# A change to a kernel

A Trainium2 kernel in raw Bass. Each change is traced through the code before it is run; then its result is given, and at the end why.

## The inputs

From the reference program:

~~~python
kernel_name = 'mk_decoder_preln_d1_seqx_r4_662c4c'
~~~

The reference program's inputs, by name, type and shape:

~~~text
x: float32 [8, 512, 512]
ctx_512: float32 [8, 1601, 128]
L0_xattn_Wq: float32 [512, 512]
L0_xattn_Wkv_expand: float32 [1024, 128]
L0_xattn_Wout: float32 [512, 512]
L0_ffn_w_gate: float32 [2048, 512]
L0_ffn_w_up: float32 [2048, 512]
L0_ffn_w_down: float32 [512, 2048]
~~~

## The kernel

This version passes the check below. Parts that the changes do not touch are left out, as marked.

~~~python
from contextlib import ExitStack
import concourse.bass as bass
from concourse import mybir
from concourse.alu_op_type import AluOpType as ALU
F32 = mybir.dt.float32
F32R = mybir.dt.float32r
I32 = mybir.dt.int32
BF16 = mybir.dt.bfloat16
FP8 = mybir.dt.float8e4
ACT = mybir.ActivationFunctionType
AX_X = mybir.AxisListType.X
P = 128
EPS = 1e-5
EXPONENT = 0x7F800000
TINY = 2.0 ** -100
BLOCK = 32
MASKED = -(2.0 ** 126)
ACT_SHIFT = 2.0 ** 4
ACT_MAX = 7.5 * 2.0 ** -6
W_ROUND = 1.5 * 2.0 ** 22
W_MAX = 6.0
INTER_LAG = 3
RING = 4
def psum_plan(T, OC):
    plan = {s: [] for s in ("T", "O", "A", "B", "C0", "C1")}
    for a in range(2):
# ... lines 27 to 40 left out
    for oc in range(OC):
        plan["TO"[oc % 2]] += [("q", oc), ("k", oc), ("outT", oc)]
        for qt in range(T):
# ... lines 44 to 60 left out
def decoder_layer(nc, x, ctx_t, wq_t, wkv_t, wo_t, w_gate, w_up, w_down, out):
    B, N, D = x.shape
    L = ctx_t.shape[1]
    I = w_gate.shape[0]
    T = N // P
    C = D // P
    OC = C
    H = 16
    HD = D // H
    IC = I // P
    HALF = P // 2
    PAIR = 2 * HD
    SCALE = float(HD) ** -0.5
    CH = 512
    WT = w_gate.shape[0] // P
# ... lines 76 to 79 left out
    with es:
        def sb(name, shape, dt=F32):
            return es.enter_context(nc.sbuf_tensor(name, shape, dt))
        def sem(name):
            return es.enter_context(nc.semaphore(name))
# ... lines 85 to 90 left out
        ident = sb("ident", [P, P])
        ident_b = sb("ident_b", [P, P], BF16)
        causal_b = sb("causal_b", [P, P], BF16)
        parity = sb("parity", [P, H])
        minus_half = sb("minus_half", [P, 1])
        x_in = sb("x_in", [P, T, D])
        ctx_in = sb("ctx_in", [P, N])
        ctx_hl = sb("ctx_hl", [P, 2, N], F32R)
        x_res = sb("x_res", [P, T, D])
        xn = sb("xn", [P, T, D])
        out_n = xn
        stats = sb("stats", [P, 3 * T, 6])
        moments = sb("moments", [P, 3 * T, 2])
        var_eps = sb("var_eps", [P, 3 * T])
        rstd = sb("rstd", [P, 3 * T])
        blockdiag = sb("blockdiag", [P, 2, C, 4 * HALF])
        mx1 = sb("mx1", [P, 2, H])
        sum1 = sb("sum1", [P, 2, H])
        rcp1 = sb("rcp1", [P, 2, H])
        nmx2 = sb("nmx2", [P, OC * T, 4])
        sum2 = sb("sum2", [P, OC * T, 4])
        rcp2 = sb("rcp2", [P, OC * T, 4])
        recip_t = sb("recip_t", [P, 2, N])
        recip_x = sb("recip_x", [P, 2, P])
        def phase(*wanted):
            with ExitStack() as room:
                return [room.enter_context(nc.sbuf_tensor(name, shape, dt)) for name, shape, dt in wanted]
        v_own, x_t, s1, p1, pt1, tmp1, o1_t = phase(
            ("v_own", [P, T, D], F32),
            ("x_t", [P, 2, D], F32),
            ("s1", [P, 2, 1024], F32),
            ("p1", [P, 2, 1024], F32),
            ("pt1", [P, 2, 1024], F32),
            ("tmp1", [P, 2, D], F32),
            ("o1_t", [P, 2, D], F32))
        q_st, k_st, p2, q_hl, x_t2, k_hl, pt2, v_sb = phase(
            ("q_st", [3 * HD, 2, 4, N], F32R),
            ("k_st", [3 * HD, 2, 4, N], F32R),
            ("p2", [P, 4, N], F32),
            ("q_hl", [P, 2, N], F32R),
            ("x_t2", [P, 2, C, N], F32R),
            ("k_hl", [P, 2, N], F32R),
            ("pt2", [P, 4, N], F32),
            ("v_sb", [P, T, D], F32))
        inter, scaled, silu, q8, iq, iq_t, xq, xq_t, top, scale6, rscale = phase(
            ("inter", [P, RING, CH], F32),
            ("scaled", [P, RING + 1, CH], F32),
            ("silu", [P, 2, CH], F32),
            ("q8", [P, RING + 2, CH], FP8),
            ("iq", [P, RING, CH], BF16),
            ("iq_t", [P, RING, CH], BF16),
            ("xq", [P, 2, D], BF16),
            ("xq_t", [P, 2, D], BF16),
            ("top", [P, RING + 1, CH // BLOCK], F32),
            ("scale6", [P, RING + 2, CH // BLOCK], F32),
            ("rscale", [P, RING + 1, CH // BLOCK], F32))
        w_raw, w_y, w_pow, w_sum, w_clip, w_q, w_top, w_s, w_r = phase(
            ("w_raw", [P, 2, 3, D], F32), ("w_y", [P, 2, 3, D], F32), ("w_pow", [P, 3, D], F32),
            ("w_sum", [P, 3, D], F32), ("w_clip", [P, 2, 3, D], F32), ("w_q", [P, 2, 3, D], BF16),
            ("w_top", [P, 2, 3 * D // BLOCK], F32), ("w_s", [P, 2, 3 * D // BLOCK], F32),
            ("w_r", [P, 2, 3 * D // BLOCK], F32))
        wq_raw, wkv_raw = phase(("wq_raw", [P, C, D], F32), ("wkv_raw", [P, 2 * D], F32))
        psum = es.enter_context(nc.psum_tensor("psum", [P, 8, 512], F32))
        SLOT = {"T": psum[:, 0:1], "O": psum[:, 1:2], "A": psum[:, 2:4], "B": psum[:, 4:6],
                "C0": psum[:, 6:7], "C1": psum[:, 7:8]}
        filled = {s: sem(f"filled_{s}") for s in SLOT}
        freed = {s: sem(f"freed_{s}") for s in SLOT}
        def where(label):
            return SLOT[slot_of[label][0]]
        def until_free(pe, label):
            s, k = slot_of[label]
            if k:
                pe.wait_ge(freed[s], k)
        def fill_done(ins, label):
            ins.then_inc(filled[slot_of[label][0]], 1)
        def until_filled(eng, label):
            s, k = slot_of[label]
            eng.wait_ge(filled[s], k + 1)
        def until_freed(eng, label):
            s, k = slot_of[label]
            eng.wait_ge(freed[s], k + 1)
        def free(ins, label):
            ins.then_inc(freed[slot_of[label][0]], 1)
        consts_done = sem("consts_done")
        pool_chain = sem("pool_chain")
        s_load = sem("s_load")
        x_loaded, ctx_loaded = sem("x_loaded"), sem("ctx_loaded")
        signals = (
            "var_ready",
            "rstd_ready",
            "dve_chain",
            "ctx_high", "ctx_ready",
            "xn1_ready", "own_ready", "s1_ready", "p1_ready", "rcp1_ready", "x1_ready",
            "xn2_ready", "xt2_high", "xt2_ready",
            "qk_high", "stacked0", "stacked1",
            "nmx_ready", "p2_ready", "values_done", "rx_ready",
            "scale_x", "q8x_ready", "xq_ready",
            "silu_ready", "scales_ready", "scaled_ready", "q8_ready", "iq_ready",
            "out_ready", "stored")
        S = {name: sem(name) for name in signals}
        per_batch = list(S.values()) + list(filled.values()) + list(freed.values()) + [x_loaded, ctx_loaded]
        def next_round():
            nc.all_engine_barrier()
            nc.gpsimd.dma_reset()
            for s in per_batch:
                nc.gpsimd.sem_clear(s)
            nc.all_engine_barrier()
        x_dram = x.rearrange("b (t p e) d -> b e p t d", t=T, e=2)
        out_dram = out.rearrange("b (t p e) d -> b e p t d", t=T, e=2)
        wq_loaded, wkv_loaded, wo_loaded, w_high = (sem(n) for n in ("wq_loaded", "wkv_loaded", "wo_loaded", "w_high"))
        with nc.Block() as block:
            @block.sync
            def _(sp):
                sp.dma_start(wq_raw[:], wq_t.rearrange("(c p) n -> p c n", p=P)).then_inc(wq_loaded, 16)
                sp.dma_start(wkv_raw[:], wkv_t).then_inc(wkv_loaded, 16)
                sp.dma_start(wo_sb[:], wo_t.rearrange("(c p) n -> p c n", p=P)).then_inc(wo_loaded, 16)
                for e in range(2):
                    sp.dma_start(x_in[e * HALF:(e + 1) * HALF], x_dram[0, e]).then_inc(wo_loaded, 16)
                sp.dma_start(ctx_in[:], ctx_t[0]).then_inc(wo_loaded, 16)
                sp.wait_ge(wo_loaded, 64)
            @block.scalar
            def _(act):
                act.wait_ge(wq_loaded, 16)
                act.copy(wq_hl[:, 0], wq_raw[:]).then_inc(w_high, 1)
                act.wait_ge(wkv_loaded, 16)
                act.copy(wkv_hl[:, 0], wkv_raw[:]).then_inc(w_high, 1)
            @block.vector
            def _(dve):
                dve.memset(blockdiag[:], 0.0).then_inc(consts_done, 1)
                dve.wait_ge(w_high, 1)
                dve.tensor_tensor(wq_hl[:, 1], wq_raw[:], wq_hl[:, 0].bitcast(F32), ALU.subtract).then_inc(consts_done, 1)
                dve.wait_ge(w_high, 2)
                dve.tensor_tensor(wkv_hl[:, 1], wkv_raw[:], wkv_hl[:, 0].bitcast(F32),
                                  ALU.subtract).then_inc(consts_done, 1)
            @block.gpsimd
            def _(pool):
                n = [0]
                def link(ins):
                    n[0] += 1
                    ins.then_inc(pool_chain, 1)
                    pool.wait_ge(pool_chain, n[0])
                link(pool.memset(minus_half[:], -0.5))
                for one in (ident, ident_b):
                    link(pool.memset(one[:], 0.0))
                    link(pool.affine_select(out=one[:], in_=one[:], compare_op=ALU.not_equal, fill=1.0,
                                            base=0, pattern=[[-1, P]], channel_multiplier=1))
                link(pool.memset(causal_b[:], 0.0))
                for e in range(2):
                    half = causal_b[e * HALF:(e + 1) * HALF]
                    link(pool.affine_select(out=half, in_=half, compare_op=ALU.is_ge, fill=MASKED, base=e,
                                            pattern=[[-1, P]], channel_multiplier=2))
                link(pool.memset(parity[:], 0.0))
                for e in range(2):
                    link(pool.memset(parity[e * HALF:(e + 1) * HALF, e:H:2], 1.0))
        NB = 3 * D // BLOCK
# ... lines 246 to 251 left out
        def load_weights(eng, k, j):
            eng.dma_start(w_raw[:, j, 0, :], wg_dram[k, j]).then_inc(wl[j], 16)
            eng.dma_start(w_raw[:, j, 1, :], wu_dram[k, j]).then_inc(wl[j], 16)
            eng.dma_start(w_raw[:, j, 2, :].rearrange("p (r c) -> p r c", r=4), wd_dram[k, j]).then_inc(wl[j], 16)
        def flat(ap):
            return ap.rearrange("p a b -> p (a b)")
        def by_block(ap):
            return flat(ap).rearrange("p (n k) -> p n k", k=BLOCK)
        def spread(ap):
            return ap.unsqueeze(2).to_broadcast([P, NB, BLOCK])
        with nc.Fori(0, WT // 2) as k:
            with nc.Block() as block:
                @block.sync
                def _(sp):
                    for j in range(2):
                        load_weights(sp, k, j)
                @block.gpsimd
                def _(pool):
                    for j in range(2):
                        pool.wait_ge(wr_ready, j + 1)
                        pool.tensor_tensor(by_block(w_y[:, j]), by_block(w_raw[:, j]), spread(w_r[:, j]),
                                           ALU.mult).then_inc(wy_ready, 1)
                    for j in range(2):
                        pool.wait_ge(wclip_ready, j + 1)
                        pool.tensor_tensor(by_block(w_q[:, j]), by_block(w_clip[:, j]), spread(w_s[:, j]),
                                           ALU.mult).then_inc(wq_ready, 1)
                @block.vector
                def _(dve):
                    n = [0]
                    def link(ins):
                        n[0] += 1
                        ins.then_inc(w_chain, 1)
                        dve.wait_ge(w_chain, n[0])
                    def scales(j):
                        dve.wait_ge(wl[j], 48)
                        link(dve.tensor_reduce(w_top[:, j], by_block(w_raw[:, j]), AX_X, ALU.max,
                                               apply_absolute_value=True))
                        bits = w_top[:, j].bitcast(I32)
                        link(dve.tensor_scalar(bits, bits, EXPONENT, None, ALU.bitwise_and))
                        link(dve.tensor_scalar(w_s[:, j], w_top[:, j], TINY, 0.25, ALU.max, ALU.mult))
                        dve.reciprocal(w_r[:, j], w_s[:, j]).then_inc(wr_ready, 1)
                    def rounded(j):
                        y = flat(w_y[:, j])
                        dve.wait_ge(wy_ready, j + 1)
                        link(dve.tensor_scalar(flat(w_pow[:]).bitcast(I32), y.bitcast(I32), EXPONENT, None,
                                               ALU.bitwise_and))
                        link(dve.tensor_scalar(flat(w_pow[:]), flat(w_pow[:]), 1.0, W_ROUND, ALU.max, ALU.mult))
                        link(dve.tensor_tensor(flat(w_sum[:]), y, flat(w_pow[:]), ALU.add))
                        link(dve.tensor_tensor(y, flat(w_sum[:]), flat(w_pow[:]), ALU.subtract))
                        dve.tensor_scalar(flat(w_clip[:, j]), y, W_MAX, -W_MAX, ALU.min,
                                          ALU.max).then_inc(wclip_ready, 1)
                    scales(0)
                    scales(1)
                    rounded(0)
                    rounded(1)
                @block.tensor
                def _(pe):
                    for j in range(2):
                        pe.wait_ge(wq_ready, j + 1)
                        for m in range(3):
                            dst = psum[:, 3 * j + m, 0:256].bitcast(BF16)
                            for c in range(4):
                                last = pe.transpose(dst[:, c * P:(c + 1) * P], w_q[:, j, m, c * P:(c + 1) * P],
                                                    ident_b[:])
                            last.then_inc(w_turned, 1)
                @block.scalar
                def _(act):
                    for j in range(2):
                        for m, w in enumerate((wg_sb, wu_sb)):
                            act.wait_ge(w_turned, 3 * j + m + 1)
                            src = psum[:, 3 * j + m, 0:256].bitcast(BF16).rearrange("p (c o) -> p c o", c=4)
                            act.copy(w[:, :, bass.ts(k * 2 + j, P)], src).then_inc(w_stored, 1)
                        act.wait_ge(w_turned, 3 * j + 3)
                        act.copy(wd_sb[:, k * 2 + j, :], psum[:, 3 * j + 2, 0:256].bitcast(BF16)).then_inc(w_stored, 1)
            nc.all_engine_barrier()
            for s in (*wl, w_chain, wy_ready, wr_ready, wclip_ready, wq_ready, w_turned, w_stored):
# ... lines 328 to 331 left out
        def until_values(eng, u):
            oc, qt = units[u]
            if qt == T - 1:
                until_filled(eng, ("outT", oc))
            else:
                eng.wait_ge(S["values_done"], (T - 1) * oc + qt + 1)
        with nc.Fori(0, B) as b:
            with nc.Block() as block:
                @block.sync
                def _(sp):
                    sp.wait_ge(S["x1_ready"], T)
                    for e in range(2):
                        rows = slice(e * HALF, (e + 1) * HALF)
                        sp.dma_start(x_in[rows], x_dram[(b + 1) % B, e]).then_inc(x_loaded, 16)
                    sp.dma_start(ctx_in[:], ctx_t[(b + 1) % B]).then_inc(ctx_loaded, 16)
                    for t in range(T):
                        sp.wait_ge(S["out_ready"], t + 1)
                        for e in range(2):
                            rows = slice(e * HALF, (e + 1) * HALF)
                            sp.dma_start(out_dram[b, e, :, t, :], x_res[rows, t, :]).then_inc(S["stored"], 16)
                    sp.wait_ge(S["stored"], 2 * 16 * T)
                    sp.wait_ge(x_loaded, 32)
                    sp.wait_ge(ctx_loaded, 16)
                @block.gpsimd
                def _(pool):
                    def power(k):
                        pool.wait_ge(S["var_ready"], k + 1)
                        pool.tensor_tensor(rstd[:, k:k + 1], var_eps[:, k:k + 1], minus_half[:],
                                           ALU.pow).then_inc(S["rstd_ready"], 1)
                    def own_values(t):
                        pool.wait_ge(S["xn1_ready"], t + 1)
                        pool.tensor_tensor(v_own[:, t, :].rearrange("p (h d) -> p h d", h=H),
                                           xn[:, t, :].rearrange("p (h d) -> p h d", h=H),
                                           parity[:].unsqueeze(2).to_broadcast([P, H, HD]),
                                           ALU.mult).then_inc(S["own_ready"], 1)
                    def add1(t):
                        until_freed(pool, ("out1T", t))
                        pool.tensor_tensor(x_res[:, t, :], tmp1[:, t % 2, :], x_in[:, t, :],
                                           ALU.add).then_inc(S["x1_ready"], 1)
                    for t in range(T):
                        power(t)
                        own_values(t)
                    for t in range(T):
                        add1(t)
                        power(T + t)
                    for oc in range(OC):
                        if oc >= 2:
                            until_filled(pool, ("scores2", oc - 2, T - 1, 1))
                        for what in "qk":
                            until_freed(pool, (what, oc))
                        for pr in range(2):
                            for hl, st, order in ((q_hl, q_st, (0, 0, 1)), (k_hl, k_st, (0, 1, 0))):
                                for hh in (2 * pr, 2 * pr + 1):
                                    for g, part in enumerate(order):
                                        pool.dma_start(st[g * HD:(g + 1) * HD, oc % 2, hh, :],
                                                       hl[hh * HD:(hh + 1) * HD, part, :]).then_inc(
                                                           S[f"stacked{pr}"], 16)
                    for pr in range(2):
                        pool.wait_ge(S[f"stacked{pr}"], 12 * 16 * OC)
                    def by_scales(dst, src, scales, signal):
                        pool.tensor_tensor(dst.rearrange("p (n k) -> p n k", k=BLOCK),
                                           src.rearrange("p (n k) -> p n k", k=BLOCK),
                                           scales.unsqueeze(2).to_broadcast([P, CH // BLOCK, BLOCK]),
                                           ALU.mult).then_inc(S[signal], 1)
                    def scale_back_x(t):
                        pool.wait_ge(S["q8x_ready"], t + 1)
                        if t >= 2:
                            until_filled(pool, ("xqT", t - 2))
                        by_scales(xq[:, t % 2, :], q8[:, RING + t % 2, :], scale6[:, RING + t % 2, :], "xq_ready")
                    def scale_inter(i):
                        pool.wait_ge(S["scales_ready"], i + 1)
                        if i >= RING:
                            pool.wait_ge(S["q8_ready"], i - RING + 1)
                        by_scales(scaled[:, i % RING, :], inter[:, i % RING, :], rscale[:, i % RING, :],
                                  "scaled_ready")
                    def scale_back(i):
                        pool.wait_ge(S["q8_ready"], i + 1)
                        if i >= RING:
                            until_filled(pool, ("interT", i - RING))
                        by_scales(iq[:, i % RING, :], q8[:, i % RING, :], scale6[:, i % RING, :], "iq_ready")
# ... lines 412 to 423 left out
                def _(dve):
                    n = [0]
                    def link(ins):
                        n[0] += 1
                        ins.then_inc(S["dve_chain"], 1)
                        dve.wait_ge(S["dve_chain"], n[0])
                    def moments_of(src, k):
                        link(dve.bn_stats(stats[:, k, :], src))
                        link(dve.bn_aggr(moments[:, k, :], stats[:, k, :]))
                        dve.tensor_scalar(var_eps[:, k:k + 1], moments[:, k, 1:2], EPS, None,
                                          ALU.add).then_inc(S["var_ready"], 1)
                    def normalise(src, dst, k):
                        dve.wait_ge(S["rstd_ready"], k + 1)
                        return dve.tensor_scalar(dst, src, moments[:, k, 0:1], rstd[:, k:k + 1],
                                                 ALU.subtract, ALU.mult)
# ... lines 439 to 441 left out
                    dve.tensor_tensor(ctx_hl[:, 1, :], ctx_in[:], ctx_hl[:, 0, :].bitcast(F32),
                                      ALU.subtract).then_inc(S["ctx_ready"], 1)
                    for t in range(T):
                        normalise(x_in[:, t, :], xn[:, t, :], t).then_inc(S["xn1_ready"], 1)
                    def shift1(t):
                        sc = where(("scores1", t)).rearrange("p a (h k) -> p (a h) k", k=HALF)
                        until_filled(dve, ("scores1", t))
                        link(dve.tensor_reduce(mx1[:, t % 2, :], sc, AX_X, ALU.max))
                        if t >= 2:
                            dve.wait_ge(S["p1_ready"], t - 1)
                        free(dve.tensor_tensor(s1[:, t % 2, :].rearrange("p (h k) -> p h k", h=H), sc,
                                               mx1[:, t % 2, :].unsqueeze(2).to_broadcast([P, H, HALF]),
                                               ALU.subtract), ("scores1", t))
                    def sums1(t):
                        dve.wait_ge(S["p1_ready"], t + 1)
                        link(dve.tensor_reduce(sum1[:, t % 2, :], p1[:, t % 2, :].rearrange("p (h k) -> p h k", h=H),
                                               AX_X, ALU.add))
                        link(dve.reciprocal(rcp1[:, t % 2, :], sum1[:, t % 2, :]))
                        dve.tensor_tensor(rcp1[:, t % 2, :], rcp1[:, t % 2, :], parity[:],
                                          ALU.mult).then_inc(S["rcp1_ready"], 1)
                    def scale1(t):
                        label = ("out1T", t)
                        until_filled(dve, label)
                        dve.wait_ge(S["rcp1_ready"], t + 1)
                        if t >= 2:
                            dve.wait_ge(S["x1_ready"], t - 1)
                        free(dve.tensor_tensor(tmp1[:, t % 2, :].rearrange("p (h d) -> p h d", h=H),
                                          where(label)[:, 0, :].rearrange("p (h d) -> p h d", h=H),
                                          rcp1[:, t % 2, :].unsqueeze(2).to_broadcast([P, H, HD]),
                                          ALU.mult), label)
                    def low_xt2(t):
                        dve.wait_ge(S["xt2_high"], t + 1)
                        cols = slice(t * P, (t + 1) * P)
                        free(dve.tensor_tensor(x_t2[:, 1, :, cols],
                                               where(("xT2", t))[:, 0, :].rearrange("p (c k) -> p c k", c=C),
                                               x_t2[:, 0, :, cols].bitcast(F32), ALU.subtract), ("xT2", t))
                    def normalise2(t):
                        normalise(x_res[:, t, :], xn[:, t, :], T + t).then_inc(S["xn2_ready"], 1)
                    for s in range(T + 4):
# ... lines 481 to 486 left out
                        if 3 <= s <= T + 2:
                            dve.wait_ge(S["x1_ready"], s - 2)
                            moments_of(x_res[:, s - 3, :], T + s - 3)
                        if 4 <= s:
                            normalise2(s - 4)
                        if 5 <= s:
                            low_xt2(s - 5)
                    low_xt2(T - 1)
                    def low_qk(oc):
                        for j, (what, hl, scale) in enumerate((("q", q_hl, SCALE), ("k", k_hl, 1.0))):
                            dve.wait_ge(S["qk_high"], 2 * oc + j + 1)
                            free(dve.scalar_tensor_tensor(out=hl[:, 1, :], in0=where((what, oc))[:, 0, :],
                                                          scalar=scale, in1=hl[:, 0, :].bitcast(F32),
                                                          op0=ALU.mult, op1=ALU.subtract), (what, oc))
                    def maxima(u):
                        oc, qt = units[u]
                        for pr in range(2):
                            until_filled(dve, ("scores2", oc, qt, pr))
                            dve.tensor_reduce(nmx2[:, u, 2 * pr:2 * pr + 2],
                                              where(("scores2", oc, qt, pr))[:, :, 0:(qt + 1) * P], AX_X, ALU.max,
                                              negate=True).then_inc(S["nmx_ready"], 1)
                    def take_probs(u):
                        oc, qt = units[u]
# ... lines 510 to 516 left out
                    def recips(u):
# ... lines 518 to 523 left out
                        dve.tensor_copy(recip_x[:, u % 2, :].rearrange("p (h d) -> p h d", h=4),
                                        rcp2[:, u, :].unsqueeze(2).to_broadcast([P, 4, HD])).then_inc(S["rx_ready"], 1)
                    def take_out(oc):
                        until_filled(dve, ("outT", oc))
                        until_freed(dve, ("recipT", oc, T - 1))
                        free(dve.tensor_tensor(out_n[:, oc, :], where(("outT", oc))[:, 0, :],
                                               recip_t[:, oc % 2, :], ALU.mult), ("outT", oc))
# ... lines 531 to 548 left out
                    def in_blocks(ap):
                        return ap.rearrange("p (n k) -> p n k", k=BLOCK)
                    def scales_of(src, r, waits=()):
# ... lines 552 to 557 left out
                        link(dve.tensor_scalar(scale6[:, r, :], top[:, r % (RING + 1), :], TINY, ACT_SHIFT, ALU.max,
                                               ALU.mult))
                    def clip(dst, src):
                        return dve.tensor_scalar(dst, src, ACT_MAX, -ACT_MAX, ALU.min, ALU.max, saturate=False)
                    def quantise_x(t):
# ... lines 563 to 586 left out
                    def round_inter(i):
                        dve.wait_ge(S["scaled_ready"], i + 1)
                        clip(q8[:, i % RING, :], scaled[:, i % RING, :]).then_inc(S["q8_ready"], 1)
                    def take_down(t):
                        label = ("down", t)
                        until_filled(dve, label)
                        dve.tensor_tensor(x_res[:, t, :], where(label)[:, 0, :], x_res[:, t, :],
                                          ALU.add).then_inc(S["out_ready"], 1)
                    quantise_x(0)
                    quantise_x(1)
# ... lines 597 to 607 left out
                def _(act):
                    act.copy(ctx_hl[:, 0, :], ctx_in[:]).then_inc(S["ctx_high"], 1)
                    def take_x1(t):
                        label = ("xT1", t)
# ... lines 612 to 614 left out
                        turned = where(label)[:, 0, :].rearrange("p (c k) -> p c k", c=C)
                        act.copy(x_t[:, t % 2, :], where(label)[:, 0, :])
                        for hh in range(4):
                            rows = slice(hh * HD, (hh + 1) * HD)
                            e = hh % 2
                            last = act.copy(blockdiag[rows, t % 2, :, hh * HALF:(hh + 1) * HALF],
                                            turned[rows, :, e * HALF:(e + 1) * HALF])
                        free(last, label)
                    def exp1(t):
                        until_freed(act, ("scores1", t))
                        if t >= 2:
                            until_filled(act, ("probsT1", t - 2, 1))
                            act.wait_ge(S["rcp1_ready"], t - 1)
                        act.activation(p1[:, t % 2, :], s1[:, t % 2, :], ACT.Exp,
                                       scale=SCALE).then_inc(S["p1_ready"], 1)
                    def take_pt1(t):
                        for h in range(2):
                            label = ("probsT1", t, h)
                            until_filled(act, label)
                            if t >= 2:
                                until_filled(act, ("out1", t - 2))
                            free(act.copy(pt1[:, t % 2, h * 512:(h + 1) * 512], where(label)[:, 0, :]), label)
                    def take_o1(t):
                        label = ("out1", t)
                        until_filled(act, label)
                        if t >= 2:
                            until_filled(act, ("out1T", t - 2))
                        free(act.copy(o1_t[:, t % 2, :], where(label)[:, 0, :]), label)
# ... lines 643 to 654 left out
                    for t in range(T):
                        label = ("xT2", t)
                        until_filled(act, label)
                        act.copy(x_t2[:, 0, :, t * P:(t + 1) * P],
                                 where(label)[:, 0, :].rearrange("p (c k) -> p c k", c=C)).then_inc(S["xt2_high"], 1)
                    def high_qk(oc):
                        for what, hl, scale in (("q", q_hl, SCALE), ("k", k_hl, 1.0)):
                            until_filled(act, (what, oc))
                            if oc:
                                for pr in range(2):
                                    act.wait_ge(S[f"stacked{pr}"], 12 * 16 * oc)
                            act.mul(hl[:, 0, :], where((what, oc))[:, 0, :], scale).then_inc(S["qk_high"], 1)
                    def exps(u):
                        oc, qt = units[u]
                        m = (qt + 1) * P
                        for hh in range(4):
                            act.wait_ge(S["nmx_ready"], 2 * u + hh // 2 + 1)
                            if u:
                                until_filled(act, ("probsT2", *units[u - 1], hh))
                            label = ("scores2", oc, qt, hh // 2)
                            ins = act.activation(p2[:, hh, 0:m], where(label)[:, hh % 2, 0:m], ACT.Exp,
                                                 bias=nmx2[:, u, hh:hh + 1], accum_out=sum2[:, u, hh:hh + 1])
                            if hh % 2:
                                free(ins, label)
                            else:
                                ins.then_inc(S["p2_ready"], 1)
                    def take_recip(u):
                        oc, qt = units[u]
                        label = ("recipT", oc, qt)
                        until_filled(act, label)
                        if oc >= 2 and qt == 0:
                            until_freed(act, ("outT", oc - 2))
                        free(act.copy(recip_t[:, oc % 2, qt * P:(qt + 1) * P], where(label)[:, 0, 0:P]), label)
# ... lines 688 to 695 left out
                    def take_xq(t):
                        label = ("xqT", t)
                        until_filled(act, label)
                        if t >= 2:
                            until_filled(act, ("gateup", 4 * (t - 2) + 3))
                        free(act.copy(xq_t[:, t % 2], where(label)[:, 0, 0:256].bitcast(BF16)), label)
                    def silus(i):
                        label = ("gateup", i)
                        until_filled(act, label)
                        if i >= 2:
                            until_freed(act, ("gateup", i - 2))
                        act.activation(silu[:, i % 2, :], where(label)[:, 0, :], ACT.Silu).then_inc(S["silu_ready"], 1)
                    def take_inter(i):
                        label = ("interT", i)
                        until_filled(act, label)
                        free(act.copy(iq_t[:, i % RING, :], where(label)[:, 0, 0:256].bitcast(BF16)), label)
                    for i in range(len(chunks) + INTER_LAG):
                        if i < len(chunks):
                            if i % 4 == 0:
                                take_xq(i // 4)
                            silus(i)
                        if i >= INTER_LAG:
                            take_inter(i - INTER_LAG)
                @block.tensor
                def _(pe):
                    def three(dst, pairs):
                        terms = [(w[i], x[j]) for i, j in ((0, 0), (0, 1), (1, 0)) for w, x in pairs]
                        for n, (w, x) in enumerate(terms):
                            last = pe.matmul(dst, w, x, start=(n == 0), stop=(n == len(terms) - 1))
                        return last
                    def turn_x1(t):
                        label = ("xT1", t)
                        until_free(pe, label)
                        pe.wait_ge(S["xn1_ready"], t + 1)
                        for c in range(C):
                            last = pe.transpose(where(label)[:, 0, c * P:(c + 1) * P],
                                                xn[:, t, c * P:(c + 1) * P], ident[:])
                        fill_done(last, label)
                    def values_of_ctx(a):
                        for j in range(2):
                            cols = slice((2 * a + j) * P, (2 * a + j + 1) * P)
                            last = three(where(("v", a))[:, j, :],
                                         [([ctx_hl[:, i, cols] for i in range(2)],
                                           [wkv_hl[:, i, D:2 * D] for i in range(2)])])
                        fill_done(last, ("v", a))
                    def score1(t):
                        label = ("scores1", t)
                        until_free(pe, label)
                        until_freed(pe, ("xT1", t))
                        for c in range(C):
                            last = pe.matmul(where(label)[:, c // 2, (c % 2) * 256:(c % 2 + 1) * 256],
                                             x_t[:, t % 2, c * P:(c + 1) * P], blockdiag[:, t % 2, c, :],
                                             start=True, stop=True)
                        fill_done(last, label)
                    def turn_p1(t):
                        pe.wait_ge(S["p1_ready"], t + 1)
                        for h in range(2):
                            label = ("probsT1", t, h)
                            until_free(pe, label)
                            for j in range(4):
                                at = h * 512 + j * P
                                last = pe.transpose(where(label)[:, 0, j * P:(j + 1) * P],
                                                    p1[:, t % 2, at:at + P], ident[:])
                            fill_done(last, label)
                    def values1(t):
                        label = ("out1", t)
                        until_free(pe, label)
                        pe.wait_ge(S["own_ready"], t + 1)
                        for j in range(H // 2):
                            if j % 4 == 0:
                                until_freed(pe, ("probsT1", t, j // 4))
                            rows = slice(j % 2 * PAIR, (j % 2 + 1) * PAIR)
                            last = pe.matmul(where(label)[rows, 0, j // 2 * P:(j // 2 + 1) * P],
                                             v_own[:, t, j * PAIR:(j + 1) * PAIR],
                                             pt1[:, t % 2, j * P:(j + 1) * P], start=True, stop=True)
                        fill_done(last, label)
# ... lines 772 to 803 left out
                    def project(oc):
                        cols = slice(oc * P, (oc + 1) * P)
                        until_free(pe, ("q", oc))
                        fill_done(three(where(("q", oc))[:, 0, :],
                                        [([wq_hl[:, i, c, cols] for i in range(2)],
                                          [x_t2[:, i, c, :] for i in range(2)]) for c in range(C)]), ("q", oc))
                        until_free(pe, ("k", oc))
                        fill_done(three(where(("k", oc))[:, 0, :],
                                        [([wkv_hl[:, i, cols] for i in range(2)],
                                          [ctx_hl[:, i, :] for i in range(2)])]), ("k", oc))
                    def score2(u):
                        oc, qt = units[u]
                        m = (qt + 1) * P
                        for pr in range(2):
                            if qt == 0:
                                pe.wait_ge(S[f"stacked{pr}"], 12 * 16 * (oc + 1))
                            label = ("scores2", oc, qt, pr)
                            until_free(pe, label)
                            for j in range(2):
                                hh = 2 * pr + j
                                pe.matmul(where(label)[:, j, 0:m], q_st[:, oc % 2, hh, qt * P:(qt + 1) * P],
                                          k_st[:, oc % 2, hh, 0:m], start=True, stop=False)
                                last = pe.matmul(where(label)[:, j, m - P:m], ident_b[:], causal_b[:],
                                                 start=False, stop=True)
                            fill_done(last, label)
                    def turn_p2(u):
                        oc, qt = units[u]
                        for hh in range(4):
                            label = ("probsT2", oc, qt, hh)
                            until_free(pe, label)
                            if hh % 2:
                                until_freed(pe, ("scores2", oc, qt, hh // 2))
                            else:
                                pe.wait_ge(S["p2_ready"], 2 * u + hh // 2 + 1)
                            for kt in range(qt + 1):
                                last = pe.transpose(where(label)[:, 0, kt * P:(kt + 1) * P],
                                                    p2[:, hh, kt * P:(kt + 1) * P], ident[:])
                            fill_done(last, label)
                    def turn_recip(u):
                        label = ("recipT", *units[u])
                        until_free(pe, label)
                        pe.wait_ge(S["rx_ready"], u + 1)
                        fill_done(pe.transpose(where(label)[:, 0, 0:P], recip_x[:, u % 2, :], ident[:]), label)
# ... lines 847 to 941 left out
def kernel(x, ctx_512, L0_xattn_Wq, L0_xattn_Wkv_expand, L0_xattn_Wout, L0_ffn_w_gate, L0_ffn_w_up, L0_ffn_w_down):
# ... lines 943 to 959 left out
    for name, a in laid.items():
        a = _np.ascontiguousarray(a)
        arrays[f"in_{name}_dram"] = a
        args.append(nc.dram_tensor(f"in_{name}_dram", a.shape, _mybir.dt.from_np(a.dtype), kind="ExternalInput").ap())
    args.append(nc.dram_tensor("out_0_dram", x.shape, _mybir.dt.from_np(_np.dtype("float32")), kind="ExternalOutput").ap())
# ... lines 965 to 968 left out
~~~

## The check

Each version is built for the chip and then run in the instruction-level simulator with its race detector on. The run must end, and the outputs must be finite and agree with the reference within bounds. A version can fail by a data race, a semaphore race, a deadlock, NaN or inf, wrong values, a read of memory that it has not written, or a refusal by the build. The simulator fills memory that was never written with NaN and refuses most reads of bytes that still belong to an earlier tile.

## Change 1, to the kernel above

~~~diff
--- before.py
+++ after.py
@@ -104,6 +104,7 @@
         var_eps = sb("var_eps", [P, 3 * T])
         rstd = sb("rstd", [P, 3 * T])
         blockdiag = sb("blockdiag", [P, 2, C, 4 * HALF])
+        k_bd = sb("k_bd", [P, 2, 2, 4, N], F32R)
         mx1 = sb("mx1", [P, 2, H])
         sum1 = sb("sum1", [P, 2, H])
         rcp1 = sb("rcp1", [P, 2, H])
@@ -123,14 +124,12 @@
             ("pt1", [P, 2, 1024], F32),
             ("tmp1", [P, 2, D], F32),
             ("o1_t", [P, 2, D], F32))
-        q_st, k_st, p2, q_hl, x_t2, k_hl, pt2, v_sb = phase(
-            ("q_st", [3 * HD, 2, 4, N], F32R),
-            ("k_st", [3 * HD, 2, 4, N], F32R),
+        x_t2, q_hl, p2, pt2, _, v_sb = phase(
+            ("x_t2", [P, 2, C, N], F32R),
+            ("q_hl", [P, 2, 2, N], F32R),
             ("p2", [P, 4, N], F32),
-            ("q_hl", [P, 2, N], F32R),
-            ("x_t2", [P, 2, C, N], F32R),
-            ("k_hl", [P, 2, N], F32R),
             ("pt2", [P, 4, N], F32),
+            ("under_phase1", [P, N], F32),
             ("v_sb", [P, T, D], F32))
         inter, scaled, silu, q8, iq, iq_t, xq, xq_t, top, scale6, rscale = phase(
             ("inter", [P, RING, CH], F32),
@@ -144,9 +143,9 @@
             ("top", [P, RING + 1, CH // BLOCK], F32),
             ("scale6", [P, RING + 2, CH // BLOCK], F32),
             ("rscale", [P, RING + 1, CH // BLOCK], F32))
-        w_raw, w_y, w_pow, w_sum, w_clip, w_q, w_top, w_s, w_r = phase(
+        w_raw, w_y, w_pow, w_clip, w_q, w_top, w_s, w_r = phase(
             ("w_raw", [P, 2, 3, D], F32), ("w_y", [P, 2, 3, D], F32), ("w_pow", [P, 3, D], F32),
-            ("w_sum", [P, 3, D], F32), ("w_clip", [P, 2, 3, D], F32), ("w_q", [P, 2, 3, D], BF16),
+            ("w_clip", [P, 2, 3, D], F32), ("w_q", [P, 2, 3, D], BF16),
             ("w_top", [P, 2, 3 * D // BLOCK], F32), ("w_s", [P, 2, 3 * D // BLOCK], F32),
             ("w_r", [P, 2, 3 * D // BLOCK], F32))
         wq_raw, wkv_raw = phase(("wq_raw", [P, C, D], F32), ("wkv_raw", [P, 2 * D], F32))
@@ -182,7 +181,7 @@
             "ctx_high", "ctx_ready",
             "xn1_ready", "own_ready", "s1_ready", "p1_ready", "rcp1_ready", "x1_ready",
             "xn2_ready", "xt2_high", "xt2_ready",
-            "qk_high", "stacked0", "stacked1",
+            "qk_high",
             "nmx_ready", "p2_ready", "values_done", "rx_ready",
             "scale_x", "q8x_ready", "xq_ready",
             "silu_ready", "scales_ready", "scaled_ready", "q8_ready", "iq_ready",
@@ -191,7 +190,6 @@
         per_batch = list(S.values()) + list(filled.values()) + list(freed.values()) + [x_loaded, ctx_loaded]
         def next_round():
             nc.all_engine_barrier()
-            nc.gpsimd.dma_reset()
             for s in per_batch:
                 nc.gpsimd.sem_clear(s)
             nc.all_engine_barrier()
@@ -217,6 +215,11 @@
             @block.vector
             def _(dve):
                 dve.memset(blockdiag[:], 0.0).then_inc(consts_done, 1)
+                dve.wait_ge(consts_done, 1)
+                for i in range(2):
+                    for part in range(2):
+                        dve.tensor_copy(k_bd[:, i, part], blockdiag[:].rearrange("p i c k -> p (i c k)").rearrange(
+                            "p (h n) -> p h n", h=4)).then_inc(consts_done, 1)
                 dve.wait_ge(w_high, 1)
                 dve.tensor_tensor(wq_hl[:, 1], wq_raw[:], wq_hl[:, 0].bitcast(F32), ALU.subtract).then_inc(consts_done, 1)
                 dve.wait_ge(w_high, 2)
@@ -296,8 +299,8 @@
                         link(dve.tensor_scalar(flat(w_pow[:]).bitcast(I32), y.bitcast(I32), EXPONENT, None,
                                                ALU.bitwise_and))
                         link(dve.tensor_scalar(flat(w_pow[:]), flat(w_pow[:]), 1.0, W_ROUND, ALU.max, ALU.mult))
-                        link(dve.tensor_tensor(flat(w_sum[:]), y, flat(w_pow[:]), ALU.add))
-                        link(dve.tensor_tensor(y, flat(w_sum[:]), flat(w_pow[:]), ALU.subtract))
+                        link(dve.tensor_tensor(flat(w_clip[:, j]), y, flat(w_pow[:]), ALU.add))
+                        link(dve.tensor_tensor(y, flat(w_clip[:, j]), flat(w_pow[:]), ALU.subtract))
                         dve.tensor_scalar(flat(w_clip[:, j]), y, W_MAX, -W_MAX, ALU.min,
                                           ALU.max).then_inc(wclip_ready, 1)
                     scales(0)
@@ -374,20 +377,6 @@
                     for t in range(T):
                         add1(t)
                         power(T + t)
-                    for oc in range(OC):
-                        if oc >= 2:
-                            until_filled(pool, ("scores2", oc - 2, T - 1, 1))
-                        for what in "qk":
-                            until_freed(pool, (what, oc))
-                        for pr in range(2):
-                            for hl, st, order in ((q_hl, q_st, (0, 0, 1)), (k_hl, k_st, (0, 1, 0))):
-                                for hh in (2 * pr, 2 * pr + 1):
-                                    for g, part in enumerate(order):
-                                        pool.dma_start(st[g * HD:(g + 1) * HD, oc % 2, hh, :],
-                                                       hl[hh * HD:(hh + 1) * HD, part, :]).then_inc(
-                                                           S[f"stacked{pr}"], 16)
-                    for pr in range(2):
-                        pool.wait_ge(S[f"stacked{pr}"], 12 * 16 * OC)
                     def by_scales(dst, src, scales, signal):
                         pool.tensor_tensor(dst.rearrange("p (n k) -> p n k", k=BLOCK),
                                            src.rearrange("p (n k) -> p n k", k=BLOCK),
@@ -493,11 +482,18 @@
                             low_xt2(s - 5)
                     low_xt2(T - 1)
                     def low_qk(oc):
-                        for j, (what, hl, scale) in enumerate((("q", q_hl, SCALE), ("k", k_hl, 1.0))):
-                            dve.wait_ge(S["qk_high"], 2 * oc + j + 1)
-                            free(dve.scalar_tensor_tensor(out=hl[:, 1, :], in0=where((what, oc))[:, 0, :],
-                                                          scalar=scale, in1=hl[:, 0, :].bitcast(F32),
-                                                          op0=ALU.mult, op1=ALU.subtract), (what, oc))
+                        dve.wait_ge(S["qk_high"], 2 * oc + 1)
+                        label = ("q", oc)
+                        free(dve.scalar_tensor_tensor(out=q_hl[:, oc % 2, 1, :], in0=where(label)[:, 0, :],
+                                                      scalar=SCALE, in1=q_hl[:, oc % 2, 0, :].bitcast(F32),
+                                                      op0=ALU.mult, op1=ALU.subtract), label)
+                        dve.wait_ge(S["qk_high"], 2 * oc + 2)
+                        label = ("k", oc)
+                        for hh in range(4):
+                            rows = slice(hh * HD, (hh + 1) * HD)
+                            last = dve.tensor_tensor(k_bd[rows, oc % 2, 1, hh, :], where(label)[rows, 0, :],
+                                                     k_bd[rows, oc % 2, 0, hh, :].bitcast(F32), ALU.subtract)
+                        free(last, label)
                     def maxima(u):
                         oc, qt = units[u]
                         for pr in range(2):
@@ -658,12 +654,15 @@
                         act.copy(x_t2[:, 0, :, t * P:(t + 1) * P],
                                  where(label)[:, 0, :].rearrange("p (c k) -> p c k", c=C)).then_inc(S["xt2_high"], 1)
                     def high_qk(oc):
-                        for what, hl, scale in (("q", q_hl, SCALE), ("k", k_hl, 1.0)):
-                            until_filled(act, (what, oc))
-                            if oc:
-                                for pr in range(2):
-                                    act.wait_ge(S[f"stacked{pr}"], 12 * 16 * oc)
-                            act.mul(hl[:, 0, :], where((what, oc))[:, 0, :], scale).then_inc(S["qk_high"], 1)
+                        if oc >= 2:
+                            until_filled(act, ("scores2", oc - 2, T - 1, 1))
+                        until_filled(act, ("q", oc))
+                        act.mul(q_hl[:, oc % 2, 0, :], where(("q", oc))[:, 0, :], SCALE).then_inc(S["qk_high"], 1)
+                        until_filled(act, ("k", oc))
+                        for hh in range(4):
+                            rows = slice(hh * HD, (hh + 1) * HD)
+                            last = act.copy(k_bd[rows, oc % 2, 0, hh, :], where(("k", oc))[rows, 0, :])
+                        last.then_inc(S["qk_high"], 1)
                     def exps(u):
                         oc, qt = units[u]
                         m = (qt + 1) * P
@@ -718,10 +717,10 @@
                             take_inter(i - INTER_LAG)
                 @block.tensor
                 def _(pe):
-                    def three(dst, pairs):
+                    def three(dst, pairs, stop=True):
                         terms = [(w[i], x[j]) for i, j in ((0, 0), (0, 1), (1, 0)) for w, x in pairs]
                         for n, (w, x) in enumerate(terms):
-                            last = pe.matmul(dst, w, x, start=(n == 0), stop=(n == len(terms) - 1))
+                            last = pe.matmul(dst, w, x, start=(n == 0), stop=(stop and n == len(terms) - 1))
                         return last
                     def turn_x1(t):
                         label = ("xT1", t)
@@ -814,17 +813,16 @@
                     def score2(u):
                         oc, qt = units[u]
                         m = (qt + 1) * P
+                        if qt == 0:
+                            until_freed(pe, ("k", oc))
                         for pr in range(2):
-                            if qt == 0:
-                                pe.wait_ge(S[f"stacked{pr}"], 12 * 16 * (oc + 1))
                             label = ("scores2", oc, qt, pr)
                             until_free(pe, label)
                             for j in range(2):
-                                hh = 2 * pr + j
-                                pe.matmul(where(label)[:, j, 0:m], q_st[:, oc % 2, hh, qt * P:(qt + 1) * P],
-                                          k_st[:, oc % 2, hh, 0:m], start=True, stop=False)
-                                last = pe.matmul(where(label)[:, j, m - P:m], ident_b[:], causal_b[:],
-                                                 start=False, stop=True)
+                                dst = where(label)[:, j, 0:m]
+                                three(dst, [([q_hl[:, oc % 2, i, qt * P:(qt + 1) * P] for i in range(2)],
+                                             [k_bd[:, oc % 2, i, 2 * pr + j, 0:m] for i in range(2)])], stop=False)
+                                last = pe.matmul(dst[:, m - P:m], ident_b[:], causal_b[:], start=False, stop=True)
                             fill_done(last, label)
                     def turn_p2(u):
                         oc, qt = units[u]
~~~

### Trace

**Step 1, the diff in order.**
- New `k_bd` [P,2,2,4,N] F32R, outside the phases.
- The phase-2 list becomes `x_t2`, `q_hl` (two buffers), `p2`, `pt2`, a pad `under_phase1` [P,N], `v_sb`. `q_st`, `k_st`, `k_hl` go.
- `w_sum` goes; `w_clip[:, j]` takes its role.
- Signals `stacked0/1` and `dma_reset` go.
- Setup: DVE waits `consts_done` 1, then makes four copies of `blockdiag` zeros into `k_bd`.
- Pool: the stacking DMAs go.
- `low_qk`, `high_qk`: q into `q_hl[:, oc % 2]`, k into 32-row diagonal pieces of `k_bd`.
- `three` gains `stop`; `score2` runs it over 128 rows and waits for `("k", oc)` freed.

**Step 2, sizes.** Four heads of HD fill 128 rows, so HD = 32, D = 512, C = 4. The rearrangement of `blockdiag` (2·4·256 = 2048) to 4·N gives N = 512, T = 4. Four gateup chunks of 512 per t give I = 2048.

**Step 3, space in bytes.** Printed persistent tensors: constants 1092, `x_in` 8192, `ctx_in` 2048, `ctx_hl` 4096, `x_res` and `xn` 16384, statistics 480, `blockdiag` 8192, `k_bd` 32768, `mx1/sum1/rcp1` 384, `nmx2/sum2/rcp2` 768, `recip_t` 4096, `recip_x` 1024: 79524. The weight tensors' declarations are left out; their uses imply 16384 + 8192 + 8192 + 3·16384 = 81920. Phase 2 is 16384 + 8192·3 + 2048 + 8192 = 51200, above the weight phase's 50304. Total 212644. The Trainium skill's SBUF page leaves 224 − 16, about 208 KiB. It fits by about 190, and rounding the small tensors to 32 bytes adds about 60. No refusal follows.

**Step 4, setup of `k_bd`.** Do the zeros exist before the copies? The memset increments `consts_done` to 1 and DVE waits for 1; nothing else increments it before that. Input and output are both [128, 4, 512]. All rows of both parts and both buffers are written before any read. Closed.

**Step 5, weight rounding.** The add writes `w_clip[:, j]` and is linked; the subtract reads it into `y` and is linked; the clip overwrites it and signals. Pool reads only after `wait_ge(wclip_ready, j + 1)`. For j = 1 another slice is used. Closed.

**Step 6, q and k values.** `high_qk(0)`: the q product raises `qk_high` to 1; four k copies follow, the last raising it to 2. DVE waits for 1 and for 2. For oc = 3 these are 7 and 8. ScalarE is a strict FIFO by the Trainium skill's tensor-engine page, so the last copy's increment covers the earlier three. Each DVE subtract takes one PSUM input and one SBUF input on the same start partition: legal. PE then waits `until_freed(pe, ("k", oc))`, and the q free precedes the k free on DVE. Closed.

**Step 7, the scores.** Rows outside head hh of `k_bd[..., hh, :]` remain zero, so the 128-row contraction gives head hh alone. `three` starts on n = 0 and adds high·high, high·low, low·high in one bank (m ≤ 512); the causal matmul adds to the last 128 columns. The same three terms as the stacked form. Closed.

**Step 8, reuse of buffers.** oc = 2 writes buffer 0, last read by `score2` at oc = 0. ACT waits `until_filled(act, ("scores2", 0, 3, 1))`, the last fill of oc 0, and matmuls complete in order. DVE follows through `qk_high`. Can this deadlock? The calling order on ACT (688 to 695) is left out; the waited fill belongs to the block two back, and no cycle is printed. With the stacking gone, no pool DMA remains in the printed batch loop, so `dma_reset` has nothing to reset there.

**Step 9, overlays.** Offsets within the shared region. Phase 1: `v_own` 0–8K, `x_t` 8–12K, `s1` 12–20K, `p1` 20–28K, `pt1` 28–36K, `tmp1` 36–40K, `o1_t` 40–44K. New phase 2: `x_t2` 0–16K, `q_hl` 16–24K, `p2` 24–32K, `pt2` 32–40K, pad 40–42K, `v_sb` 42–50K. Formerly `x_t2` began at exactly 44K and `v_sb` at 72K, both above phase 1.

**Step 10, `x_t2` over `v_own`, `x_t`, `s1`.** Is phase 1 finished with them? The xT2 copies on ACT follow the phase-1 helpers. If the left-out calls there end with `take_o1(3)`, its `until_filled(act, ("out1", 3))` puts all reads of `v_own` and `x_t` earlier, and the reads of `s1` in `exp1` too, since PE waits for `p1_ready` before it fills `probsT1` and then `out1`. `low_xt2` waits `xt2_high`. It closes as far as printed; `q_hl`, `p2`, `pt2` are later still.

**Step 11, `v_sb` over `o1_t`.** Is 42K high enough? Phase 1 ends at 45056 bytes and `v_sb` begins at 43008. So `v_sb[:, 0, :]` occupies exactly the bytes of `o1_t[:, 1, :]`, which `take_o1(1)` and `take_o1(3)` write: `act.copy(o1_t[:, t % 2, :], ...)`. The pad's name says `v_sb` is to sit above phase 1, yet it is one 2 KiB row short.
The copy from `("v", a)` to `v_sb` is left out. Printed signs place it early: `ctx_hl` high is ACT's first instruction, DVE makes the low part before any `xn1_ready`, `values_of_ctx` needs nothing of x, and `psum_plan` opens with `for a in range(2)`. In that order, V rows 0–127 are stored, then replaced by attention-1 output at t = 1 and t = 3. The later PE reads of key tile 0 get finite, wrong numbers. All of that is likely ordered through semaphores: PE reuses the bank of `("v", 0)` only after ACT's copy frees it, ACT's `take_o1(1)` waits for a later PE fill, and the PE reads of `v_sb` follow later ACT signals, so no race is implied.
If the copy came after `turn_o1(3)`, the overlap would be harmless; if between, a race. The printed code cannot exclude these.

**Step 12, phase 3 overlay.** It ends near 42K and is written after attention has produced the residual; the last readers of `x_t2`, `q_hl`, `p2`, `pt2` are upstream of it. Closed as far as printed.

**Step 13, weighing.** The new score path, its waits and the space hold. The one open fault is the 2 KiB overlap of `v_sb[:, 0]` with `o1_t[:, 1]`. With context values stored early, as the printed order suggests, every query tile would use a destroyed V tile in the second attention. The forecast is wrong values, with a data race as the lesser possibility and a pass if the copy is late.

Verdict before the run: it gives wrong values (chance of passing: 32 in 100).

### Result

The version read memory that it had not written, or went out of bounds.

~~~text
RuntimeError: Attempt to read data for sbuf tensor v_sb (id: 48) accessed memory that's potentially conflicting with
  - o1_t (line 118, 
~~~

## Trying a fix

Step 11 found this fault: the message refuses a read of `v_sb` (id 48) because of `o1_t` (line 118; the rest is cut). This repair starts `v_sb` at 45056. A 4 KiB pad would total 214692 against about 212,800, so phase-2-only `recip_t` becomes the pad.

~~~diff
--- before.py
+++ after.py
@@ -112,5 +112,4 @@
         sum2 = sb("sum2", [P, OC * T, 4])
         rcp2 = sb("rcp2", [P, OC * T, 4])
-        recip_t = sb("recip_t", [P, 2, N])
         recip_x = sb("recip_x", [P, 2, P])
         def phase(*wanted):
@@ -125,10 +124,10 @@
             ("tmp1", [P, 2, D], F32),
             ("o1_t", [P, 2, D], F32))
-        x_t2, q_hl, p2, pt2, _, v_sb = phase(
+        x_t2, q_hl, p2, pt2, recip_t, v_sb = phase(
             ("x_t2", [P, 2, C, N], F32R),
             ("q_hl", [P, 2, 2, N], F32R),
             ("p2", [P, 4, N], F32),
             ("pt2", [P, 4, N], F32),
-            ("under_phase1", [P, N], F32),
+            ("recip_t", [P, 2, N], F32),
             ("v_sb", [P, T, D], F32))
         inter, scaled, silu, q8, iq, iq_t, xq, xq_t, top, scale6, rscale = phase(
~~~

`recip_t` fills 40960 to 45056 and `v_sb` begins where phase 1 ends. The total becomes 212644 − 4096 + 2048 = 210596, under about 212,800. The new risk is `recip_t` over `o1_t`: `take_recip` waits for a PE fill that likely follows every read of `o1_t`, and phase 3 ends at 38912. A left-out early use of `recip_t`, or a hidden fault after the first `v_sb` read, remains possible but less likely. Chance of passing: 88 in 100.

The patched version passed the check.

The run confirms that `v_sb` starting at 45056 clears the refused read and that nothing else fails; the patched version was not run on a chip. The patch cures the fault, adds no wait and keeps the whole change except the pad. Calling `recip_t` "phase-2-only" guesses at left-out lines, and the totals rest on left-out weight declarations. The pass supports both without proving either.

## Why change 1 failed

`phase` closes its `ExitStack` before the next list is laid out, so the lists share bytes. The deciding rule is in the check: most reads of bytes that still belong to an earlier tile are refused. In the original kernel `v_sb` began at 73728 bytes, above phase 1, which protected it.

With the likely order a chip would be harmed too: the bytes are physically shared, and the first 128 key rows of V would be replaced by attention output. No chip run shows this.

The trace in hindsight. Step 11 found the overlap and the likely order, then concluded that "the later PE reads of key tile 0 get finite, wrong numbers". It assumed the run would reach the comparison. The check's own text says the simulator "refuses most reads of bytes that still belong to an earlier tile", so the refusal comes at the read, before any value is compared. That sentence should have decided the forecast for a refused read over wrong values, and step 13 repeated the error.

Step 12's "ends near 42K" is wrong: the phase-3 list sums to 38912 bytes, or 38 KiB. This is below `v_sb` in the failing version, and below both `recip_t` and `v_sb` in the patched version.

Step 6 used strict FIFO to cover completion of three earlier ScalarE copies. The Trainium skill gives FIFO queues for that engine, which supports the claim. The patched version leaves those copies as they were and passed.

To carry over. When a change resizes hand-overlaid phase buffers, compare the start of every buffer filled early with the end of the earlier phase in bytes. If a later write of the other tensor lands on bytes of it that are then read without having been written again, forecast the simulator's refusal at the read, which the check gives for most such reads, rather than wrong values.
